# A change to a kernel

A Trainium2 kernel in raw Bass. Each change is traced through the code before it is run; then its result is given, and at the end why.

## The inputs

From the reference program:

~~~python
kernel_name = 'mk_adaln_attn_ffn_d1_seqx_r4_5d9666'
~~~

The reference program's inputs, by name, type and shape:

~~~text
x: float32 [32, 64, 512]
itok_B_0_7: int32 [32]
itok_B_1_198: int32 [32]
L0_cond_weights: float32 [8, 64, 64]
L0_attn_Wq: float32 [2048, 512]
L0_attn_bq: float32 [2048]
L0_attn_Wk: float32 [512, 512]
L0_attn_bk: float32 [512]
L0_attn_Wv: float32 [512, 512]
L0_attn_bv: float32 [512]
L0_attn_Wo: float32 [512, 2048]
L0_cond2_weights: float32 [200, 64, 64]
L0_ffn_Wr: float32 [16, 512]
L0_ffn_br: float32 [16]
L0_ffn_W1: float32 [2048, 512]
L0_ffn_W2: float32 [512, 2048]
~~~

## The kernel

This version passes the check below. Parts that the changes do not touch are left out, as marked.

~~~python
import concourse.bass as bass
from concourse import mybir
from contextlib import ExitStack
F32 = mybir.dt.float32
F16 = mybir.dt.float16
I32 = mybir.dt.int32
U32 = mybir.dt.uint32
ALU = mybir.AluOpType
ACT = mybir.ActivationFunctionType
AX = mybir.AxisListType
B, C, T = 32, 64, 512
H, KVH, D = 16, 4, 128
GQ = H // KVH
NB, TOPK = 16, 4
KC = T // 128
GB = 8
NG = B // GB
TOK = GB * C
NP = GB // 2
DV = D + 1
WS = 32.0
AS = 16.0
EPS = 1e-6
UNDERFLOW = -104.0
SQ_, SA_, SF_ = H + NP, KVH * NP, NP + 6 * NP
A_CR = 8
GS = NG - 1
NT = GS * NP
NS = NT * TOPK + NB - 1
NQ = (NS + 3) // 4
ROWS = NS * 128
NX, NY, NC = 16, 3, 3
D_0 = 6
T_PE = 10
R_OWN, P_OWN = 5 + 2 * NP, 24
ORDER = [(0, 0), (0, 1), (1, 0), (0, 2), (1, 1), (0, 3), (1, 2), (1, 3)]
def same_step(g, h):
    return g > 0 and h in (7, 11)
def seq(layer, g, p):
    return NP * ORDER.index((layer, g)) + p
def adaln_attn_ffn(nc, x_d, i1_d, i2_d, cw_d, cw2_d, wq_d, wk_d, wv_d, wo_d, bq_d, bk_d, bv_d,
                   wr_d, br_d, w1_d, w2_d, x1_d, mask_d, out_d):
    ctx = ExitStack()
    with ctx:
        def sb(name, shape, dt):
            return ctx.enter_context(nc.sbuf_tensor(name, shape, dt))
        def pb(name):
            return ctx.enter_context(nc.psum_tensor(name, [128, 512], F32))
        def sem(name):
            return ctx.enter_context(nc.semaphore(name))
# ... lines 51 to 64 left out
        iota = sb("iota", [128, NB], F32)
        rows = sb("rows", [128, 2, 2 * T], F16)
        xin = sb("xin", [128, 2, T], F32)
        xs = sb("xs", [128, 2, 2, T], F16)
# ... lines 69 to 72 left out
        kvf = sb("kvf", [128, 2, KVH * D], F32)
        kf, vf = kvf[:, 0, :], kvf[:, 1, :]
        sk = sb("sk", [128, 2, 2, KVH * D], F16)
        vsb = sb("vs", [128, 4 * KVH * DV], F16)
        vs = vsb[:].rearrange("p (s a h d) -> p s a h d", s=2, a=2, h=KVH)
        kv = sb("kv", [128, 2, GB, KVH, DV], F16)
        e = sb("e", [128, 2, TOK], F32)
        u = sb("u", [128, 2, TOK], F32)
        sq = sb("sq", [128, 2, 2, GB, GQ // 2, C, 2], F16)
        att = sb("att", [128, 2, 4, 128], F32)
        att16 = sb("att16", [128, 2, 2, 4, 128], F16)
        den = sb("den", [128, 4], F32)
        rden = sb("rden", [128, 4], F32)
        mids = sb("mids", [128, 2 * H * TOK], F16)
        mid_a = mids[:].rearrange("p (q m n) -> p q m n", q=SA_, m=8)
        mid_h = mids[:].rearrange("p (q a t s h) -> p q a t s h", q=SA_, a=2, t=2, h=2)
        xres = sb("xres", [128, 2, T], F32)
        w2flat = (wkv[:].rearrange("p w a k n -> p (w a k n)"),
                  kv[:].rearrange("p a b j d -> p (a b j d)")[:, 0:H * T])
        w2s = tuple(w.rearrange("p (h t) -> p h t", h=H) for w in w2flat)
        hT2 = sk[:].rearrange("p s a (k t) -> p s a k t", k=KC)
        stage = e[:]
        split = u[:].rearrange("p s t -> p (s t)").bitcast(F16).rearrange("p (a k n) -> p a k n", a=2, k=2)
        wstage = mids[:].bitcast(F32).rearrange("p (c n) -> p c n", n=512)
        zeros = sq[:].rearrange("p s a b t c h -> p (s a b t c h)")[:, 0:512]
        turned_rows = (kvf[:, 0, :].bitcast(F16), kvf[:, 1, :].bitcast(F16), rows[:, 0, :], rows[:, 1, :])
        slot = sb("slot", [128, NT, TOPK], U32)
        tri = sb("tri", [128, 128], F16)
        ones = sb("ones", [128, 128], F16)
        id16 = sb("id16", [128, 128], F16)
        tcol = sb("tcol", [128, 1], F32)
        mx = sb("mx", [128, NP], F32)
        pad = sb("pad", [128, 1], F32)
        mask = sb("mask", [128, NP, NB], F16)
        cnt = sb("cnt", [128, 2, NB], F32)
        caps = sb("caps", [128, 5, NB], F32)
        off = sb("off", [128, NB], F32)
        last_page = sb("last_page", [128, 1], F32)
        owner = sb("owner", [128, NB], F32)
        scan = sb("scan", [128, 3, 8 + NB], F32)
        tabf = sb("tabf", [128, 1], F16)
        tab = wr32[0:1, :, :].rearrange("p k n -> p (k n)").bitcast(I32)
        eq = ku[:, 0:128].bitcast(F16).rearrange("p (t k n) -> p t k n", t=NP, k=TOPK)
        prod = ku[:, 128:384].rearrange("p (t k n) -> p t k n", t=NP, k=TOPK)
        pos = ku[:, 384:448].rearrange("p (t n) -> p t n", t=NP)
        over = ku[:, 448:512].rearrange("p (t n) -> p t n", t=NP)
        lg = ku[:, 128:192].rearrange("p (t n) -> p t n", t=NP)
        top = ku[:, 192:224].rearrange("p (t k) -> p t k", t=NP)
        topi = ku[:, 224:256].bitcast(U32).rearrange("p (t k) -> p t k", t=NP)
        topf = ku[:, 256:288].rearrange("p (t k) -> p t k", t=NP)
        need4 = ku[:, 128:192].rearrange("p (t n) -> p t n", t=NP)
        pgs, first1, jump, claim1, claim, delta, grow = (ku[:, 192 + 16 * i:208 + 16 * i] for i in range(7))
        shift = ku[:, 304:368].rearrange("p (t n) -> p t n", t=NP)
        maskT = ku[0:NB, 128:384].bitcast(F16)
        att16s = (att16[:, 0, :, :, :], att16[:, 1, :, :, :],
                  xres[:, 1, :].bitcast(F16).rearrange("p (a t d) -> p a t d", a=2, t=4))
        midf = mids[:].bitcast(F32).rearrange("p (n f) -> p n f", n=SA_)
        xsf = xs[:].rearrange("p s a t -> p (s a t)").bitcast(F32).rearrange("p (s f) -> p s f", s=2)
        skf = sk[:].rearrange("p s a t -> p (s a t)").bitcast(F32).rearrange("p (s f) -> p s f", s=2)
        vsf = vsb[:, 0:2048].bitcast(F32).rearrange("p (s f) -> p s f", s=2)
        att16f = att16[:].rearrange("p s a t d -> p (s a t d)").bitcast(F32).rearrange("p (s f) -> p s f", s=2)
        x1k = (att[:, 0, :, :].rearrange("p t d -> p (t d)"), att[:, 1, :, :].rearrange("p t d -> p (t d)"),
               att16f[:, 0, :], att16f[:, 1, :])
        spare = sq[:].rearrange("p s a b t c h -> p (s a b t c h)")
        xT = tuple(r.rearrange("p (j t) -> p j t", j=8) for r in turned_rows) \
            + tuple(spare[:, 1024 * i:1024 * i + 1024].rearrange("p (j t) -> p j t", j=8) for i in range(8)) \
            + tuple(mid_a[:, NP * c, :, :] for c in range(4))
        eg = e
        hs = u[:].rearrange("p s t -> p (s t)").bitcast(F16).rearrange("p (s a t) -> p s a t", s=2, a=2)
        yb = (skf[:, 0, :], skf[:, 1, :], vsf[:, 0, :], vsf[:, 1, :])
        ed = xin
        hd = wb
        cb = ((midf[:, 1, :], midf[:, 2, :], midf[:, 3, :], midf[:, 5, :], midf[:, 6, :]),
              (midf[:, 7, :], midf[:, 9, :], midf[:, 10, :], midf[:, 11, :], midf[:, 13, :]),
              (midf[:, 14, :], midf[:, 15, :], xsf[:, 0, :], xsf[:, 1, :], xres[:, 0, :]))
        rb = (bk1[:], bv[:], xres[:, 1, :], cb[2][4])
        M_T = NT - len(rb)
        xg_d = nc.dram_tensor("xg_dram", [ROWS, 2 * T], F16, kind="Internal").ap()
        ws_d = nc.dram_tensor("ws_dram", [16, 128, 2, 1024], F16, kind="Internal").ap()
        y_d = nc.dram_tensor("y_dram", [ROWS, T], F32, kind="Internal").ap()
        Q = [pb(f"Q{i}") for i in range(2)]
        F = [pb(f"F{i}") for i in range(2)]
        M = [ctx.enter_context(nc.psum_tensor(f"M{i}", [128, 2, 512], F32)) for i in range(2)]
        YB = (F[1][:], M[0][:, 0, :], M[0][:, 1, :])
        idx_in = [sem(f"idx_in{i}") for i in range(2)]
        bias_in = sem("bias_in")
        consts_in = sem("consts_in")
        pool_consts = sem("pool_consts")
        dve_consts = sem("dve_consts")
        zeros_set = sem("zeros_set")
        act_consts = sem("act_consts")
        w_in = [sem(f"w_in{i}") for i in range(4)]
        w_hi = sem("w_hi")
        w_lo = sem("w_lo")
        st_in = sem("st_in")
        st_hi = sem("st_hi")
        st_lo = sem("st_lo")
        st_out = sem("st_out")
        w1_ld = sem("w1_ld")
        w2_ld = sem("w2_ld")
        x_in = [sem(f"x_in{i}") for i in range(2)]
        x_hi = sem("x_hi")
        x_lo = sem("x_lo")
        cond_done = sem("cond_done")
        hT_hi = sem("hT_hi")
        f_read = sem("f_read")
        k_done = sem("k_done")
        v_done = sem("v_done")
        k_exp = sem("k_exp")
        k_elu = sem("k_elu")
        sk_hi = sem("sk_hi")
        sk_lo = sem("sk_lo")
        vs_hi = sem("vs_hi")
        vs_lo = sem("vs_lo")
        kv_done = sem("kv_done")
        kv_hi = sem("kv_hi")
        q_done = sem("q_done")
        q_free = [sem(f"q_free{i}") for i in range(2)]
        e_ready = sem("e_ready")
        e_hi = sem("e_hi")
        e_free = sem("e_free")
        heads_free = sem("heads_free")
        m_free = sem("m_free")
        att_hi = sem("att_hi")
        att_lo = sem("att_lo")
        turned = [sem(f"turned{i}") for i in range(3)]
        pt_done = sem("pt_done")
        pt_read = sem("pt_read")
        res_x = [sem(f"res_x{i}") for i in range(2)]
        o_free = sem("o_free")
        res_in = [sem(f"res_in{i}") for i in range(2)]
        stored = [sem(f"stored{i}") for i in range(2)]
        pool_late = sem("pool_late")
        hT2_hi = sem("hT2_hi")
        hT2_lo = sem("hT2_lo")
        rows_in = [sem(f"rows_in{i}") for i in range(NP)]
        routed = sem("routed")
        lg_read = sem("lg_read")
        nrm_own = sem("nrm_own")
        rt_own = sem("rt_own")
        masked = sem("masked")
        cummed = sem("cummed")
        placed = sem("placed")
        scat = [sem(f"scat{i}") for i in range(NP)]
        tab_own = sem("tab_own")
        filled = sem("filled")
        state_set = sem("state_set")
        po_own = sem("po_own")
        tab_ps = sem("tab_ps")
        tab_sb = sem("tab_sb")
        x_ld = [sem(f"x_ld{i}") for i in range(NX)]
        w1_done = sem("w1_done")
        g_read = sem("g_read")
        hs_hi = sem("hs_hi")
        hs_lo = sem("hs_lo")
        w2_done = sem("w2_done")
        y_act = sem("y_act")
        y_dve = sem("y_dve")
        y_st = [sem(f"y_st{i}") for i in range(4)]
        got = [sem(f"got{i}") for i in range(NC)]
        sum_own = sem("sum_own")
        summed = sem("summed")
        out_st = [sem(f"out_st{i}") for i in range(NC)]
        r_in = sem("r_in")
        out_act = sem("out_act")
        maskT_ps = sem("maskT_ps")
        maskT_sb = sem("maskT_sb")
        d1_done = sem("d1_done")
        d_read = sem("d_read")
        d_masked = sem("d_masked")
        d_hi = sem("d_hi")
        d_lo = sem("d_lo")
        d2_done = sem("d2_done")
        fin = sem("fin")
        fin_st = sem("fin_st")
        CONDS = [("cond", p, 0) for p in range(NP)]
        KVS = [("kv", p, n) for p in range(NP) for n in range(4)]
        PROJ = [(w, p, 0) for p in range(NP) for w in ("k", "v")]
        STEADY = CONDS + PROJ[:4] + KVS[:4] + PROJ[4:6] + KVS[4:8] + PROJ[6:8] + KVS[8:]
        FIRST = CONDS[:2] + PROJ[:2] + CONDS[2:] + STEADY[6:]
        def bank(order, use):
            kind, p, n = use
            if kind == "kv" and order is FIRST:
                return M[n // 2][:, n % 2, :], 2 + n
            i = {"cond": p % 2, "k": 0, "v": 1, "kv": n % 2}[kind]
            return F[i], i
        def read(order, kind, p, n=0):
            return order.index((kind, p, n)) + 1
        def bank_read(order, kind, p, n=0):
            at = order.index((kind, p, n))
            same = [i for i in range(at) if bank(order, order[i])[1] == bank(order, order[at])[1]]
            return same[-1] + 1 if same else None
        UNITS = [(w, k, 0) for w in range(2) for k in range(0, KC, 2)]
        UNITS += [(2, k, j) for j in range(KVH) for k in range(0, KC, 2)] + [(3, h, 0) for h in range(0, H, 2)]
        W_Q, W_O, W_ALL = 4, 12, 20
        S_1, S_ALL = 8, 16
        def unit_at(v, part):
            w, rows, cols = UNITS[v]
            if w == 3:
                return wb[:, part, rows:rows + 2, :]
            return (wk[:, part, :, :], wv[:, part, :, :], wa[:, part, :, :])[w][:, rows:rows + 2, cols * 512:(cols + 1) * 512]
        def units(g):
            return range(6 * g, min(6 * g + 6, S_ALL))
        PASSES = ((0, 0), (0, 1), (1, 0))
        block = ctx.enter_context(nc.Block())
        @block.sync
        def _(sp):
            for q in stored:
                sp.sem_inc(q, 16)
            sp.dma_start(idx[0:1, 0, :], i1_d.rearrange("(a n) -> a n", a=1)).then_inc(idx_in[0], 16)
            def load_x(layer, g, p):
                n = seq(layer, g, p)
                s = n % 2
                src, w_d, m = (x_d, cw_d, 8) if layer == 0 else (x1_d, cw2_d, 200)
                t = g * GB + 2 * p
                if n >= 2:
                    sp.wait_ge(x_lo, n - 1)
                if layer == 1 and g < GS:
                    sp.wait_ge(stored[s], 16 * (2 * g + p // 2 + 2))
                if layer == 0 or g < GS:
                    sp.dma_start(xin[:, s, :], src[t:t + 2, :, :].rearrange("b c t -> (b c) t")).then_inc(x_in[s], 16)
                if n == 0:
                    sp.wait_ge(idx_in[0], 16)
                    sp.wait_ge(pool_consts, 1)
                for h in range(1 if n < 2 else 2):
                    i = sp.value_load(idx[0:1, layer, t + h:t + h + 1], min_val=0, max_val=m - 1)
                    sp.dma_start(cw[64 * h:64 * h + 64, s, 64 * h:64 * h + 64],
                                 w_d[bass.ds(i, 1), :, :].rearrange("a c d -> (a c) d")).then_inc(x_in[s], 16)
            def load_res(g, p):
                s = p % 2
                t = g * GB + 2 * p
                if g == GS and p == 3:
                    sp.wait_ge(pt_done, 2 * (SA_ - 1 - T_PE))
                else:
                    sp.wait_ge(stored[s], 16 * (2 * g + p // 2 + 1))
                if p == 1:
                    sp.wait_ge(turned[2], 16 * ((SA_ * g + SA_) // 3))
                sp.dma_start(xres[:, s, :], x_d[t:t + 2, :, :].rearrange("b c t -> (b c) t")).then_inc(res_in[s], 16)
            def load_last_res(p):
                t = GS * GB + 2 * p
                sp.wait_ge(x_lo, seq(1, GS - 1, NP - 1) + 1)
                sp.dma_start(xin[:, p - 1, :], x_d[t:t + 2, :, :].rearrange("b c t -> (b c) t")).then_inc(res_x[p - 1], 16)
            def store(g, p):
                s = p % 2
                t = g * GB + 2 * p
                sp.wait_ge(q_free[s], (SQ_ // 2) * g + H // 2 + p // 2 + 2)
                sp.dma_start(x1_d[t:t + 2, :, :].rearrange("b c t -> (b c) t"), xres[:, s, :]).then_inc(stored[s], 16)
            def fill(i0, i1):
                for i in range(i0, i1):
                    sp.dma_start(xg_d.rearrange("(p r) c -> p r c", p=128)[:, i, :], rows[:, 0, :]).then_inc(filled, 16)
            def turn(g, n):
                m = SA_ * g + n
                sp.wait_ge(att_lo, m + 1)
                if n == 0:
                    sp.wait_ge(o_free, NP * g + 1)
                sp.dma_start_transpose(mid_a[:, n, :, :], att16s[m % 3].rearrange("p a t d -> p (a t d)"))\
                    .then_inc(turned[m % 3], 16)
            def turn_rows(m):
                s, p = m % 2, m % NP
                sp.wait_ge(hT2_lo, m + 1)
                if p < 2:
                    sp.wait_ge(sk_lo, NP * (m // NP + 2))
                    sp.wait_ge(vs_lo, NP * (m // NP + 2))
                elif m < NP:
                    sp.wait_ge(filled, 16 * NS)
                else:
                    sp.wait_ge(scat[p], 64 * (m // NP))
                sp.dma_start_transpose(turned_rows[p].rearrange("p (j t) -> p j t", j=8),
                                       hT2[:, s, :, :, :].rearrange("p a k t -> p (a k t)")).then_inc(rows_in[p], 16)
            def first_body():
                load_x(0, 1, 0)
                load_x(0, 1, 1)
                load_res(0, 0)
                sp.wait_ge(state_set, 1)
                for h in range(7):
                    sp.wait_ge(q_free[h % 2], h // 2 + 2)
                    fill(3 * h, 3 * h + 3)
                for n in range(13):
                    turn(0, n)
                    fill(21 + 2 * n, 23 + 2 * n)
                    if n == 3:
                        load_x(0, 1, 2)
                    if n == 4:
                        load_x(0, 1, 3)
                for n in range(13, 16):
                    turn(0, n)
                load_res(0, 1)
                fill(47, 52)
                store(0, 0)
                load_res(0, 2)
                fill(52, 56)
                store(0, 1)
                load_x(1, 0, 0)
                load_res(0, 3)
                fill(56, 60)
                store(0, 2)
                load_x(1, 0, 1)
                fill(60, NS)
                store(0, 3)
            def rows_part(g):
                load_x(1, g - 1, 2)
                load_x(1, g - 1, 3)
                load_res(g, 0)
                turn_rows(NP * g - 4)
                turn_rows(NP * g - 3)
                if g < GS:
                    load_x(0, g + 1, 0)
                turn_rows(NP * g - 2)
                if g < GS:
                    load_x(0, g + 1, 1)
                turn_rows(NP * g - 1)
            def body(g):
                rows_part(g)
                for n in range(16):
                    turn(g, n)
                    if n == 3:
                        load_x(0, g + 1, 2)
                    if n == 4:
                        load_x(0, g + 1, 3)
                load_res(g, 1)
                store(g, 0)
                load_res(g, 2)
                store(g, 1)
                load_x(1, g, 0)
                load_res(g, 3)
                store(g, 2)
                load_x(1, g, 1)
                store(g, 3)
            def last_body(g):
                rows_part(g)
                for n in range(T_PE):
                    turn(g, n)
                    if n == 3:
                        load_x(1, g, 0)
                    if n == 4:
                        load_x(1, g, 1)
                    if n in (6, 7):
                        load_last_res(n - 5)
                for t in range(8):
                    load_slots(t)
                load_res(g, 3)
                for t in range(8, 12):
                    load_slots(t)
                load_x(1, g, 2)
                load_x(1, g, 3)
                for t in range(12, NX):
                    load_slots(t)
            def load_weights(q):
                w, rows_, cols = UNITS[2 * q]
                w_d = (wk_d, wv_d, wq_d, wo_d)[w]
                if q >= 4:
                    sp.wait_ge(w_lo, 2 * (q - 3))
                sp.dma_start(wstage[:, 4 * (q % 4):4 * (q % 4) + 4, :],
                             w_d[rows_ * 128:(rows_ + 4) * 128, cols * 512:(cols + 1) * 512]
                             .rearrange("(k p) n -> p k n", p=128)).then_inc(w_in[q % 4], 16)
            load_x(0, 0, 0)
            load_x(0, 0, 1)
            load_weights(1)
            for n, (b_sb, b_d) in enumerate(((bk1, bk_d), (bv, bv_d))):
                sp.dma_start(b_sb[:], b_d.rearrange("(a n) -> a n", a=1).to_broadcast([128, 512])).then_inc(bias_in, 16)
                load_x(0, 0, 2 + n)
            sp.dma_start(bq[:], bq_d).then_inc(consts_in, 16)
            sp.dma_start(brb[:], br_d.rearrange("(a n) -> a n", a=1).to_broadcast([128, NB])).then_inc(consts_in, 16)
            sp.dma_start(wr32[:], wr_d.rearrange("(k p) n -> p k n", p=128)).then_inc(consts_in, 16)
            for q in range(2, 10):
                load_weights(q)
            sp.dma_start(idx[0:1, 1, :], i2_d.rearrange("(a n) -> a n", a=1)).then_inc(idx_in[1], 16)
            sp.wait_ge(idx_in[1], 16)
            def load_slots(t):
                if t == 0:
                    for q in scat:
                        sp.wait_ge(q, 64 * GS)
                elif t == 4:
                    sp.wait_ge(heads_free, SA_ * NG + A_CR)
                elif t == 12:
                    sp.wait_ge(o_free, NP * GS + 2)
                elif t >= NX:
                    sp.wait_ge(w1_done, (t - NX) // 4 + 1)
                sp.dma_start_transpose(xT[t % NX], xg_d[128 * t:128 * t + 128, :]).then_inc(x_ld[t % NX], 16)
            def store_slots(t):
                if t % 2 == 0:
                    sp.wait_ge(y_act, t // 2 + 1)
                else:
                    sp.wait_ge(y_dve, t // 2 + 1)
                sp.dma_start(y_d[128 * t:128 * t + 128, :], yb[t % 4]).then_inc(y_st[t % 4], 16)
            def store_dense(p):
                sp.wait_ge(fin, p + 1)
                t = GS * GB + 2 * p
                sp.dma_start(out_d[t:t + 2, :, :].rearrange("b c t -> (b c) t"), x1k[p]).then_inc(fin_st, 16)
            first_body()
            for g in range(1, NG - 1):
                body(g)
            last_body(NG - 1)
            for q in range(NQ + 1):
                if 0 < q <= NQ - NX // 4:
                    for t in range(4 * q + NX - 4, min(4 * q + NX, NS)):
                        load_slots(t)
                if q:
                    for t in range(4 * q - 4, min(4 * q, NS)):
                        store_slots(t)
            for p in range(NP):
                store_dense(p)
            sp.wait_ge(fin_st, 16 * NP)
            for c in range(NC):
                sp.wait_ge(out_st[c], 16 * ((M_T - 1 - c + NC - 1) // NC))
            sp.wait_ge(out_act, 16 * (NT - M_T + 1))
        @block.gpsimd
        def _(pool):
            pool.memset(cw[:], 0.0).then_inc(pool_consts, 1)
            pool.memset(ones[:], 1.0).then_inc(pool_consts, 1)
            pool.iota(iota[:], pattern=[[1, NB]], base=0, channel_multiplier=0,
                      allow_small_or_imprecise_dtypes=True).then_inc(pool_consts, 1)
            pool.wait_ge(pool_consts, 3)
            pool.iota(tcol[:], pattern=[[0, 1]], base=0, channel_multiplier=1,
                      allow_small_or_imprecise_dtypes=True).then_inc(pool_consts, 1)
            def late_consts():
                pool.affine_select(out=id16[:], in_=ones[:], compare_op=ALU.is_equal, fill=0.0, base=0,
                                   pattern=[[1, 128]], channel_multiplier=-1).then_inc(pool_late, 1)
                pool.affine_select(out=tri[:], in_=ones[:], compare_op=ALU.is_gt, fill=0.0, base=0,
                                   pattern=[[1, 128]], channel_multiplier=-1).then_inc(pool_late, 1)
                pool.iota(off[:], pattern=[[128, NB]], base=0, channel_multiplier=0,
                          allow_small_or_imprecise_dtypes=True).then_inc(pool_late, 1)
                pool.affine_select(out=owner[:], in_=iota[:], compare_op=ALU.is_equal, fill=0.0, base=0,
                                   pattern=[[1, NB]], channel_multiplier=-1).then_inc(pool_late, 1)
            def x_split(layer, g, p):
                n = seq(layer, g, p)
                s = n % 2
                pool.wait_ge(x_hi, n + 1)
                pool.tensor_tensor(xs[:, s, 1, :], x1k[p] if (layer, g) == (1, GS) else xin[:, s, :], xs[:, s, 0, :], ALU.subtract)
                pool.tensor_tensor(cws[:, s, 1, :], cw[:, s, :], cws[:, s, 0, :], ALU.subtract).then_inc(x_lo, 1)
            def kv_split(g, p):
                s = p % 2
                pool.wait_ge(sk_hi, g * NP + p + 1)
                pool.tensor_tensor(sk[:, s, 1, :], kf, sk[:, s, 0, :], ALU.subtract).then_inc(sk_lo, 1)
                pool.wait_ge(vs_hi, g * NP + p + 1)
                pool.tensor_tensor(vs[:, s, 1, :, 0:D], vf.rearrange("p (h d) -> p h d", h=KVH),
                                   vs[:, s, 0, :, 0:D], ALU.subtract).then_inc(vs_lo, 1)
            def scatter(m):
                p = m % NP
                if m == 0:
                    pool.wait_ge(filled, 16 * NS)
                pool.wait_ge(placed, m // NP + 1)
                pool.wait_ge(rows_in[p], 16 * (m // NP + 1))
                for k in range(TOPK):
                    pool.indirect_dma_start(xg_d, bass.IndirectOffsetOnAxis(ap=slot[:, m, k:k + 1], axis=0),
                                            turned_rows[p], None).then_inc(scat[p], 16)
            for p in range(NP):
                x_split(0, 0, p)
            for p in range(NP):
                kv_split(0, p)
            late_consts()
            for p in range(NP):
                x_split(0, 1, p)
            for p in range(NP):
                kv_split(1, p)
            for g in range(1, NG - 1):
                m = NP * (g - 1)
                for p in range(NP):
                    x_split(1, g - 1, p)
                x_split(0, g + 1, 0)
                x_split(0, g + 1, 1)
                scatter(m)
                x_split(0, g + 1, 2)
                scatter(m + 1)
                x_split(0, g + 1, 3)
                kv_split(g + 1, 0)
                kv_split(g + 1, 1)
                scatter(m + 2)
                scatter(m + 3)
                kv_split(g + 1, 2)
                kv_split(g + 1, 3)
            for p in range(NP):
                x_split(1, GS - 1, p)
            scatter(NT - NP)
            m = SA_ * GS + T_PE - 1
            pool.wait_ge(turned[m % 3], 16 * (m // 3 + 1))
            for m in range(NT - NP + 1, NT):
                scatter(m)
            for p in range(NP):
                x_split(1, GS, p)
            def gather(m):
                c = m % NC
                pages = min(NP * NP * (m // NP + 2), NS)
                for i, q in enumerate(y_st):
                    pool.wait_ge(q, 16 * len(range(i, pages, 4)))
                if m == 0:
                    pool.wait_ge(o_free, NP * NG + 1)
                    pool.wait_ge(q_free[0], (SQ_ // 2) * NG + 1)
                if m < 2 * NP:
                    pool.wait_ge(w1_done, 2 * NP + 1 + m)
                if m >= M_T:
                    pool.wait_ge(summed, m - NC + 1)
                elif m >= NC:
                    pool.wait_ge(out_st[c], 16 * (m // NC))
                for k in range(TOPK):
                    pool.indirect_dma_start(cb[c][k], None, y_d[0:128 * pages, :],
                                            bass.IndirectOffsetOnAxis(ap=slot[:, m, k:k + 1], axis=0)).then_inc(got[c], 16)
                if m < M_T:
                    pool.dma_start(cb[c][4], x1_d[2 * m:2 * m + 2, :, :].rearrange("b c t -> (b c) t")).then_inc(got[c], 16)
            def store_sum(m):
                pool.wait_ge(summed, m + 1)
                pool.dma_start(out_d[2 * m:2 * m + 2, :, :].rearrange("b c t -> (b c) t"), cb[m % NC][4])\
                    .then_inc(out_st[m % NC], 16)
            gather(0)
            for m in range(1, M_T):
                gather(m)
                store_sum(m - 1)
            for m in range(M_T, NT):
                gather(m)
        @block.scalar
        def _(act):
            act.wait_ge(dve_consts, 1)
            nc.scalar.activation(bq1[:, 0:1], negone[:], ACT.Exp)
            act.wait_ge(idx_in[0], 16)
            act.wait_ge(pool_consts, 1)
            for p in range(2):
                i = act.value_load(idx[0:1, 0, 2 * p + 1:2 * p + 2], min_val=0, max_val=7)
                act.dma_start(cw[64:128, p, 64:128], cw_d[bass.ds(i, 1), :, :].rearrange("a c d -> (a c) d"))\
                    .then_inc(x_in[p], 16)
            act.dma_start(wstage[:, 0:4, :], wk_d.rearrange("(k p) n -> p k n", p=128)).then_inc(w_in[0], 16)
            def constants():
                act.wait_ge(consts_in, 48)
                act.wait_ge(dve_consts, 3)
                nc.scalar.activation(bq1[:], bq[:], ACT.Identity, bias=1.0).then_inc(act_consts, 1)
                nc.scalar.activation(wr[:, 0, :, :], wr32[:], ACT.Copy).then_inc(act_consts, 1)
            def x_high(layer, g, p):
                n = seq(layer, g, p)
                s = n % 2
                if (layer, g) == (1, GS):
                    act.wait_ge(x_in[s], 48 * ((seq(1, GS, 0) // 2)) + 32 * (p // 2 + 1))
                    act.wait_ge(q_free[s], (SQ_ // 2) * g + H // 2 + p // 2 + 2)
                else:
                    act.wait_ge(x_in[s], 48 * (n // 2 + 1))
                if n >= 2:
                    act.wait_ge(cond_done, n - 1)
                nc.scalar.activation(xs[:, s, 0, :], x1k[p] if (layer, g) == (1, GS) else xin[:, s, :], ACT.Copy)
                nc.scalar.activation(cws[:, s, 0, :], cw[:, s, :], ACT.Copy).then_inc(x_hi, 1)
            def cond_high(g, p):
                act.wait_ge(cond_done, seq(0, g, p) + 1)
                if g:
                    act.wait_ge(q_done, H * g)
                nc.scalar.activation(hT[:, 0, :, p * 128:(p + 1) * 128], F[p % 2][:].rearrange("p (k n) -> p k n", k=KC),
                                     ACT.Copy).then_inc(hT_hi, 1)
            def cond2_high(m):
                s = m % 2
                act.wait_ge(cond_done, seq(1, m // NP, m % NP) + 1)
                if m % NP >= 2:
                    act.wait_ge(routed, m - 1)
                    act.wait_ge(rows_in[m % NP - 2], 16 * (m // NP + 1))
                nc.scalar.activation(hT2[:, s, 0, :, :], F[0][:].rearrange("p (k n) -> p k n", k=KC),
                                     ACT.Copy).then_inc(hT2_hi, 1)
            def cond3_high(p):
                act.wait_ge(cond_done, seq(1, GS, p) + 1)
                nc.scalar.activation(hT[:, 0, :, p * 128:(p + 1) * 128], F[0][:].rearrange("p (k n) -> p k n", k=KC),
                                     ACT.Copy).then_inc(hT2_hi, 1)
            def mask_high():
                act.wait_ge(maskT_ps, 1)
                nc.scalar.activation(maskT, F[0][0:NB, :], ACT.Copy).then_inc(maskT_sb, 1)
            def k_expo(g, p, f, order=STEADY):
                act.wait_ge(f_read, f + read(order, "k", p))
                if g or p:
                    act.wait_ge(sk_lo, g * NP + p)
                if g >= 2 and p == 0:
                    act.wait_ge(scat[0], 64 * (g - 1))
                nc.scalar.activation(kf, ku[:], ACT.Exp, bias=negone[:]).then_inc(k_exp, 1)
            def k_high(g, p):
                s = p % 2
                act.wait_ge(k_elu, g * NP + p + 1)
                if g or p >= 2:
                    act.wait_ge(kv_done, 4 * (g * NP + p - 1))
                if g >= 2 and p < 2:
                    act.wait_ge(routed, NP * (g - 1))
                    act.wait_ge(rows_in[2 + p], 16 * (g - 1))
                nc.scalar.activation(sk[:, s, 0, :], kf, ACT.Copy).then_inc(sk_hi, 1)
            def v_high(g, p, f, order=STEADY):
                s = p % 2
                act.wait_ge(f_read, f + read(order, "v", p))
                nc.scalar.activation(vs[:, s, 0, :, 0:D], vf.rearrange("p (h d) -> p h d", h=KVH),
                                     ACT.Copy).then_inc(vs_hi, 1)
            def kvprod_high(g, p, order=STEADY, n0=0, n1=4):
                for n in range(n0, n1):
                    jj, b = n // 2, n % 2
                    act.wait_ge(kv_done, 4 * (g * NP + p) + n + 1)
                    act.wait_ge(heads_free, SA_ * g + A_CR)
                    nc.scalar.activation(kv[:, 0, 2 * p + b, 2 * jj:2 * jj + 2, :],
                                         bank(order, ("kv", p, n))[0][:, 0:2 * DV].rearrange("p (j d) -> p j d", j=2), ACT.Copy).then_inc(kv_hi, 1)
            def q_read(g, h):
                s = h % 2
                act.wait_ge(q_done, H * g + h + 1)
                act.wait_ge(e_free, H * g + h + 1)
                nc.scalar.activation(e[:, s, :], Q[s][:], ACT.Exp, bias=bq[:, h:h + 1], scale=1.0 / WS)
                nc.scalar.activation(u[:, s, :], Q[s][:], ACT.Identity, bias=bq1[:, h:h + 1],
                                     scale=1.0 / WS).then_inc(q_free[s], 1)
            def q_high(g, h):
                act.wait_ge(e_ready, H * g + h + 1)
                act.wait_ge(heads_free, SA_ * g + 4 * (h // GQ) - 4 + A_CR)
                nc.scalar.activation(sq[:, (h // GQ) % 2, 0, :, h % GQ // 2, :, h % 2],
                                     e[:, h % 2, :].rearrange("p (b s) -> p b s", b=GB), ACT.Copy).then_inc(e_hi, 1)
# ... lines 671 to 680 left out
            def turn_high(n):
                act.wait_ge(pt_done, 2 * (n - T_PE) + 1)
                nc.scalar.activation(mid_a[:, n, 0:4, :], F[1][:].rearrange("p (k n) -> p k n", k=KC),
                                     ACT.Copy).then_inc(pt_read, 1)
            def fetch(v):
                if v == 6 * (v // 6):
                    act.wait_ge(e_free, H * (v // 6 + 1) + 2)
                else:
                    act.wait_ge(st_lo, v)
                w_d, r, cols = (w1_d, 2 * (v % 2), v // 2) if v < S_1 else (w2_d, 2 * (v - S_1), 0)
                act.dma_start(stage, w_d[r * 128:(r + 2) * 128, cols * 512:(cols + 1) * 512]
                              .rearrange("(k p) n -> p k n", p=128)).then_inc(st_in, 16)
            def split_high(v):
                act.wait_ge(st_in, 16 * (v + 1))
                if v != 6 * (v // 6):
                    act.wait_ge(st_out, 16 * v)
                nc.scalar.activation(split[:, 0, :, :], stage, ACT.Copy, scale=WS).then_inc(st_hi, 1)
            def keep(v):
                act.wait_ge(st_lo, v + 1)
                act.dma_start(ws_d[v, :, :, :], split.rearrange("p a k n -> p a (k n)")).then_inc(st_out, 16)
                if v + 1 in units(v // 6):
                    fetch(v + 1)
            def load_w1(c):
                for v in (2 * c, 2 * c + 1):
                    for a in range(2):
                        act.dma_start(wa[:, a, 2 * (v % 2):2 * (v % 2) + 2, 512 * c:512 * c + 512],
                                      ws_d[v, :, a, :].rearrange("p (k n) -> p k n", k=2)).then_inc(w1_ld, 16)
# ... lines 708 to 818 left out
            def weight_high(v0, v1):
                for v in range(v0, v1):
                    act.wait_ge(w_in[v // 2 % 4], 16 * (v // 8 + 1))
                    c = 2 * v % 16
                    nc.scalar.activation(unit_at(v, 0), wstage[:, c:c + 2, :], ACT.Copy, scale=WS).then_inc(w_hi, 1)
# ... lines 824 to 866 left out
            def y_evict(t):
                act.wait_ge(w2_done, t + 1)
                if t >= 4:
                    act.wait_ge(y_st[t % 4], 16 * (t // 4))
                nc.scalar.activation(yb[t % 4], YB[t % NY], ACT.Copy, scale=1.0 / WS).then_inc(y_act, 1)
            def dense_high(i):
                act.wait_ge(d_masked, i + 1)
                if i == 0:
                    act.wait_ge(o_free, NP * NG + 1)
                nc.scalar.activation(hd[:, 0, i, :], ed[:, i % 2, :], ACT.Copy).then_inc(d_hi, 1)
            def dense_gelu(i):
                act.wait_ge(d1_done, i + 1)
                if i >= 2:
                    act.wait_ge(d_lo, i - 1)
                nc.scalar.activation(ed[:, i % 2, :], Q[i % 2][:], ACT.Gelu, bias=zero[:], scale=1.0 / WS).then_inc(d_read, 1)
            def dense(i):
                if 1 <= i <= NB:
                    dense_high(i - 1)
                if i < NB:
                    dense_gelu(i)
            for q in range(NQ + 1):
# ... lines 888 to 902 left out
                if q >= D_0:
                    dense(2 * (q - D_0))
            act.wait_ge(q_free[1], (SQ_ // 2) * NG + 1)
            act.wait_ge(out_st[2], 16 * 2)
            for m in range(M_T, NT):
# ... lines 908 to 913 left out
        def _(dve):
            ctx.enter_context(nc.allow_low_precision(reason="whole numbers, exact in these types"))
            for q in q_free:
                dve.sem_inc(q, 1)
            dve.sem_inc(e_free, 2)
# ... lines 919 to 925 left out
            last.then_inc(dve_consts, 1)
            nc.vector.memset(rows[:, 0, :], 0.0).then_inc(state_set, 1)
            nc.vector.memset(cnt[:], 0.0)
            for k in range(5):
                nc.vector.memset(caps[:, k, :], 128.0 * k)
            nc.vector.memset(last_page[:], NB - 1.0)
            nc.vector.memset(scan[:], 0.0).then_inc(state_set, 1)
            def bias_one():
                dve.wait_ge(bias_in, 32)
                nc.vector.tensor_scalar(bk1[:], bk1[:], 1.0, None, ALU.add).then_inc(dve_consts, 1)
                dve.wait_ge(dve_consts, 4)
            def router_low():
                dve.wait_ge(act_consts, 2)
                nc.vector.tensor_tensor(wr[:, 1, :, :], wr32[:], wr[:, 0, :, :], ALU.subtract).then_inc(dve_consts, 1)
            def cond_low(g, p):
                dve.wait_ge(hT_hi, g * NP + p + 1)
                nc.vector.tensor_tensor(hT[:, 1, :, p * 128:(p + 1) * 128], F[p % 2][:].rearrange("p (k n) -> p k n", k=KC),
                                        hT[:, 0, :, p * 128:(p + 1) * 128], ALU.subtract).then_inc(f_read, 1)
            def cond2_low(m):
                s = m % 2
                dve.wait_ge(hT2_hi, m + 1)
                nc.vector.tensor_tensor(hT2[:, s, 1, :, :], F[0][:].rearrange("p (k n) -> p k n", k=KC),
                                        hT2[:, s, 0, :, :], ALU.subtract).then_inc(hT2_lo, 1)
            def cond3_low(p):
                dve.wait_ge(hT2_hi, NT + p + 1)
                nc.vector.tensor_tensor(hT[:, 1, :, p * 128:(p + 1) * 128], F[0][:].rearrange("p (k n) -> p k n", k=KC),
                                        hT[:, 0, :, p * 128:(p + 1) * 128], ALU.subtract).then_inc(hT2_lo, 1)
            def k_bias(g, p):
                dve.wait_ge(k_done, g * NP + p + 1)
                if g >= 2 and p == 0:
                    dve.wait_ge(placed, g - 1)
                nc.vector.scalar_tensor_tensor(out=ku[:], in0=F[0][:], scalar=1.0 / WS, in1=bk1[:],
                                               op0=ALU.mult, op1=ALU.add).then_inc(f_read, 1)
# ... lines 959 to 966 left out
            def k_max(g, p):
                dve.wait_ge(k_exp, g * NP + p + 1)
                nc.vector.scalar_tensor_tensor(out=kf, in0=kf, scalar=1.0, in1=ku[:],
                                               op0=ALU.min, op1=ALU.max).then_inc(k_elu, 1)
            def kvprod_low(g, p, order=STEADY, n0=0, n1=4):
                for n in range(n0, n1):
                    jj, b = n // 2, n % 2
                    dve.wait_ge(kv_hi, 4 * (g * NP + p) + n + 1)
                    nc.vector.tensor_tensor(kv[:, 1, 2 * p + b, 2 * jj:2 * jj + 2, :],
                                            bank(order, ("kv", p, n))[0][:, 0:2 * DV].rearrange("p (j d) -> p j d", j=2),
                                            kv[:, 0, 2 * p + b, 2 * jj:2 * jj + 2, :], ALU.subtract).then_inc(f_read, 1)
            def q_max(g, h):
                s = h % 2
                dve.wait_ge(q_free[s], (SQ_ // 2) * g + h // 2 + 2)
                nc.vector.scalar_tensor_tensor(out=e[:, s, :], in0=e[:, s, :], scalar=1.0, in1=u[:, s, :],
                                               op0=ALU.min, op1=ALU.max).then_inc(e_ready, 1)
            def q_low(g, h):
                dve.wait_ge(e_hi, H * g + h + 1)
                nc.vector.tensor_tensor(sq[:, (h // GQ) % 2, 1, :, h % GQ // 2, :, h % 2],
                                        e[:, h % 2, :].rearrange("p (b s) -> p b s", b=GB),
                                        sq[:, (h // GQ) % 2, 0, :, h % GQ // 2, :, h % 2], ALU.subtract).then_inc(e_free, 1)
# ... lines 988 to 1000 left out
            def att_low(g, n):
                s = n % 2
                dve.wait_ge(att_hi, SA_ * g + n + 1)
                a16 = att16s[(SA_ * g + n) % 3]
                nc.vector.tensor_tensor(a16[:, 1, :, :], att[:, s, :, :], a16[:, 0, :, :], ALU.subtract).then_inc(att_lo, 1)
            def add_res(g, p):
# ... lines 1007 to 1020 left out
                nc.vector.scalar_tensor_tensor(out=x1k[p] if g == GS else xres[:, s, :], in0=Q[s][:],
                                               scalar=1.0 / (WS * AS),
                                               in1=xin[:, p - 1, :] if g == GS and p in (1, 2) else xres[:, s, :],
                                               op0=ALU.mult, op1=ALU.add).then_inc(q_free[s], 1)
            def route(gg):
                at = R_OWN * gg
# ... lines 1027 to 1113 left out
            def page_blocks():
                dve.wait_ge(po_own, P_OWN * GS)
                nc.vector.tensor_reduce(tabf[0:NS, :], owner[0:NS, :], AX.X, ALU.add).then_inc(tab_own, 1)
            def table():
                dve.wait_ge(tab_ps, 1)
                nc.vector.tensor_copy(tab[:, 0:NS], F[1][0:1, 256:256 + NS]).then_inc(tab_sb, 1)
            def turn_low(n):
                dve.wait_ge(pt_done, 2 * (n - T_PE) + 2)
                nc.vector.tensor_copy(mid_a[:, n, 4:8, :], F[1][:].rearrange("p (k n) -> p k n", k=KC)).then_inc(pt_read, 1)
            def split_low(v):
                dve.wait_ge(st_hi, v + 1)
                nc.vector.scalar_tensor_tensor(out=split[:, 1, :, :], in0=stage, scalar=WS,
                                               in1=split[:, 0, :, :], op0=ALU.mult, op1=ALU.subtract).then_inc(st_lo, 1)
# ... lines 1127 to 1220 left out
            def weight_low(v0, v1):
                for v in range(v0, v1):
                    dve.wait_ge(w_hi, v + 1)
                    c = 2 * v % 16
                    nc.vector.scalar_tensor_tensor(out=unit_at(v, 1), in0=wstage[:, c:c + 2, :], scalar=WS,
                                                   in1=unit_at(v, 0), op0=ALU.mult, op1=ALU.subtract).then_inc(w_lo, 1)
# ... lines 1227 to 1251 left out
            dve.wait_ge(pool_late, 4)
            dve.wait_ge(state_set, 2)
            for g in range(NG - 1):
                body(g)
            last_body(NG - 1)
            def gelu_low(q):
                s = q % 2
                dve.wait_ge(hs_hi, q + 1)
                nc.vector.tensor_tensor(hs[:, s, 1, :], eg[:, s, :], hs[:, s, 0, :], ALU.subtract).then_inc(hs_lo, 1)
            def y_evict(t):
                dve.wait_ge(w2_done, t + 1)
                if t >= 4:
                    dve.wait_ge(y_st[t % 4], 16 * (t // 4))
                nc.vector.tensor_scalar(yb[t % 4], YB[t % NY], 1.0 / WS, None, ALU.mult).then_inc(y_dve, 1)
            def dense_low(i):
                dve.wait_ge(d_hi, i + 1)
                nc.vector.tensor_tensor(hd[:, 1, i, :], ed[:, i % 2, :], hd[:, 0, i, :], ALU.subtract).then_inc(d_lo, 1)
            def dense_mask(i):
                s = i % 2
                dve.wait_ge(d_read, i + 1)
                nc.vector.tensor_tensor(ed[:, s, :], ed[:, s, :], F[0][:], ALU.mult).then_inc(d_masked, 1)
            def dense(i):
                if 1 <= i <= NB:
                    dense_low(i - 1)
                if i < NB:
                    dense_mask(i)
            def finish_dense(p):
                dve.wait_ge(d2_done, p + 1)
                nc.vector.scalar_tensor_tensor(out=x1k[p], in0=Q[p % 2][:], scalar=1.0 / WS, in1=x1k[p],
                                               op0=ALU.mult, op1=ALU.add).then_inc(fin, 1)
# ... lines 1282 to 1294 left out
            for q in range(NQ + 1):
# ... lines 1296 to 1299 left out
                if q < NQ:
                    gelu_low(q)
                if q and 4 * q - 1 < NS:
                    y_evict(4 * q - 1)
                if q == 0:
# ... lines 1305 to 1322 left out
        def _(pe):
            pe.sem_inc(heads_free, A_CR)
            pe.sem_inc(o_free, 1)
            def product(out, lhs, rhs, k, n):
                for q, (a, b) in enumerate(PASSES):
                    last = nc.tensor.matmul(out, lhs(a), rhs(b), start=(k == 0 and q == 0),
                                            stop=(k == n - 1 and q == len(PASSES) - 1))
                return last
# ... lines 1331 to 1357 left out
            def router(m):
                s, p = m % 2, m % NP
                pe.wait_ge(hT2_lo, m + 1)
                for k in range(KC):
                    last = product(F[1][:, p * NB:(p + 1) * NB], lambda a: hT2[:, s, a, k, :], lambda b: wr[:, b, k, :], k, KC)
                last.then_inc(routed, 1)
            def dense_router():
                pe.wait_ge(hT2_lo, NT + NP)
                for p in range(NP):
                    for k in range(KC):
                        last = product(F[0][:, p * NB:(p + 1) * NB], lambda a: hT[:, a, k, p * 128:(p + 1) * 128],
                                       lambda b: wr[:, b, k, :], k, KC)
                    last.then_inc(routed, 1)
            def turn_mask():
                pe.wait_ge(masked, GS + 1)
                for p in range(NP):
                    last = nc.tensor.matmul(F[0][0:NB, p * 128:(p + 1) * 128], mask[:, p, :], id16[:], start=True, stop=True)
                last.then_inc(maskT_ps, 1)
# ... lines 1376 to 1388 left out
            def project(g, p, n, f, order=STEADY):
                pe.wait_ge(f_read, f + max(read(order, "cond", p), bank_read(order, "kv"[n], p)))
                for k in range(KC):
                    last = product(F[n][:], lambda a: hT[:, a, k, p * 128:(p + 1) * 128],
                                   lambda b: (wk, wv)[n][:, b, k, :], k, KC)
                last.then_inc((k_done, v_done)[n], 1)
# ... lines 1395 to 1408 left out
            def wide(g, h):
                pe.wait_ge(q_free[h % 2], (SQ_ // 2) * g + h // 2 + 1)
                if h % 4 == 0 and g == 0:
                    pe.wait_ge(w_lo, W_Q + h // 2 + 2)
                for k in range(KC):
                    last = product(Q[h % 2][:], lambda a: wa[:, a, k, h * D:(h + 1) * D], lambda b: hT[:, b, k, :], k, KC)
                last.then_inc(q_done, 1)
# ... lines 1416 to 1425 left out
            def output(g, p, c, part=range(4)):
                if c == 0 and 0 in part:
                    pe.wait_ge(q_free[p % 2], (SQ_ // 2) * g + H // 2 + p // 2 + 1)
                if g == 0:
                    pe.wait_ge(w_lo, W_O + 2 * (c + 1))
# ... lines 1431 to 1440 left out
            BETWEEN = {(0, n): (1, n + 1) for n in range(3)}
# ... lines 1442 to 1473 left out
            def turn_table():
                pe.wait_ge(tab_own, 1)
                nc.tensor.matmul(F[1][0:1, 256:256 + NS], tabf[0:NS, :], id16[0:NS, 0:NS],
                                 start=True, stop=True).then_inc(tab_ps, 1)
            def body(g, f):
# ... lines 1479 to 1503 left out
            def turn(n, a):
                if a == 0:
                    pe.wait_ge(att_lo, SA_ * GS + n + 1)
                if n + a > T_PE:
                    pe.wait_ge(pt_read, 2 * (n - T_PE) + a)
                else:
                    pe.wait_ge(tab_sb, 1)
                att16 = att16s[(SA_ * GS + n) % 3]
                for t in range(4):
                    last = nc.tensor.matmul(F[1][:, 128 * t:128 * t + 128], att16[:, a, t, :], id16[:], start=True, stop=True)
                last.then_inc(pt_done, 1)
# ... lines 1515 to 1549 left out
            def start_warm(n):
                for _ in range(n):
                    nc.tensor.matmul(Q[1][:], zeros[:, 0:128], zeros, start=True, stop=True)
# ... lines 1553 to 1578 left out
            def first_page(t):
# ... lines 1580 to 1587 left out
                for k in range(KC):
                    last = product(M[1][:, q % 2, j * 128:(j + 1) * 128], lambda a: wa[:, a, k, bass.ds(expert[t] * 128, 128)],
                                   lambda b: xT[t % NX][:, 4 * b + k, :], k, KC)
                if j == 3 or t == NS - 1:
                    last.then_inc(w1_done, 1)
            def second_page(t):
# ... lines 1594 to 1605 left out
            def dense_first(i, part):
                if 0 in part:
                    if i < 2:
                        pe.wait_ge(q_free[i], (SQ_ // 2) * NG + 1)
                    else:
                        pe.wait_ge(d_read, i - 1)
# ... lines 1612 to 1631 left out
            def dense(i, part=range(4)):
                if i < NB:
                    dense_first(i, part)
                else:
                    dense_second((i - NB) // 4, i % 4, part)
            def beside(q, part):
                if q == 0:
                    output(GS, 3, 2, part)
                elif q > D_0:
                    dense(2 * (q - D_0) - 1, part)
            pe.wait_ge(tab_sb, 1)
            for q in range(NQ + 1):
# ... lines 1644 to 1651 left out
                if q:
                    second_page(4 * q - 4)
                    second_page(4 * q - 3)
                if 4 * q + 3 < NS:
                    first_page(4 * q + 3)
                if q:
                    second_page(4 * q - 2)
                    if 4 * q - 1 < NS:
                        second_page(4 * q - 1)
                if q == 0:
# ... lines 1662 to 1673 left out
_SHAPE = (B, C, T)
def kernel(**inputs):
# ... lines 1676 to 1681 left out
    laid = {
        "x": arr["x"], "i1": arr["itok_B_0_7"], "i2": arr["itok_B_1_198"],
        "cw": arr["L0_cond_weights"], "cw2": arr["L0_cond2_weights"],
        "wq": arr["L0_attn_Wq"].T, "wk": arr["L0_attn_Wk"].T, "wv": arr["L0_attn_Wv"].T, "wo": arr["L0_attn_Wo"].T,
# ... lines 1686 to 1689 left out
    for name, a in laid.items():
        a = _np.ascontiguousarray(a)
        arrays[f"in_{name}_dram"] = a
        args.append(nc.dram_tensor(f"in_{name}_dram", a.shape, _mybir.dt.from_np(a.dtype), kind="ExternalInput").ap())
    args.append(nc.dram_tensor("x1_dram", _SHAPE, _mybir.dt.float32, kind="Internal").ap())
    args.append(nc.dram_tensor("mask_dram", (NB, TOK), _mybir.dt.float16, kind="Internal").ap())
    args.append(nc.dram_tensor("out_0_dram", _SHAPE, _mybir.dt.float32, kind="ExternalOutput").ap())
# ... lines 1697 to 1700 left out
~~~

## The check

Each version is built for the chip and then run in the instruction-level simulator with its race detector on. The run must end, and the outputs must be finite and agree with the reference within bounds. A version can fail by a data race, a semaphore race, a deadlock, NaN or inf, wrong values, a read of memory that it has not written, or a refusal by the build. The simulator fills memory that was never written with NaN and refuses most reads of bytes that still belong to an earlier tile.

## Change 1, to the kernel above

~~~diff
--- before.py
+++ after.py
@@ -343,13 +343,11 @@
                 load_x(0, 1, 0)
                 load_x(0, 1, 1)
                 load_res(0, 0)
-                sp.wait_ge(state_set, 1)
-                for h in range(7):
+                for h in range(6):
                     sp.wait_ge(q_free[h % 2], h // 2 + 2)
-                    fill(3 * h, 3 * h + 3)
+                    fill(26 + 3 * h, 29 + 3 * h)
                 for n in range(13):
                     turn(0, n)
-                    fill(21 + 2 * n, 23 + 2 * n)
                     if n == 3:
                         load_x(0, 1, 2)
                     if n == 4:
@@ -357,7 +355,7 @@
                 for n in range(13, 16):
                     turn(0, n)
                 load_res(0, 1)
-                fill(47, 52)
+                fill(44, 52)
                 store(0, 0)
                 load_res(0, 2)
                 fill(52, 56)
@@ -434,8 +432,17 @@
             sp.dma_start(bq[:], bq_d).then_inc(consts_in, 16)
             sp.dma_start(brb[:], br_d.rearrange("(a n) -> a n", a=1).to_broadcast([128, NB])).then_inc(consts_in, 16)
             sp.dma_start(wr32[:], wr_d.rearrange("(k p) n -> p k n", p=128)).then_inc(consts_in, 16)
-            for q in range(2, 10):
+            for q in range(2, 6):
                 load_weights(q)
+            sp.wait_ge(state_set, 1)
+            fill(0, 4)
+            load_weights(6)
+            fill(4, 10)
+            load_weights(7)
+            fill(10, 20)
+            load_weights(8)
+            load_weights(9)
+            fill(20, 26)
             sp.dma_start(idx[0:1, 1, :], i2_d.rearrange("(a n) -> a n", a=1)).then_inc(idx_in[1], 16)
             sp.wait_ge(idx_in[1], 16)
             def load_slots(t):
~~~

### Trace

1. The diff, hunk by hunk.
- Hunk 1 (`first_body`): `sp.wait_ge(state_set, 1)` goes. The q loop shrinks from `range(7)` to `range(6)` and its fills become `fill(26 + 3 * h, 29 + 3 * h)`. The fill inside the 13-trip turn loop goes. Touched: `rows[:, 0, :]`, `xg_d`, `filled`, `q_free`.
- Hunk 2 (`first_body`): `fill(47, 52)` becomes `fill(44, 52)`.
- Hunk 3 (sync prologue): `range(2, 10)` of `load_weights` is cut at 6. The `state_set` wait comes next, then weights 6 to 9 with fills 0 to 26 among them. Touched: `wstage` (which is `mids`), `w_in`, `filled`.

2. Constants. NG = 4, GS = 3, NP = 4, so NT = 12, NS = 12*4 + 15 = 63, ROWS = 8064, SQ_ = 20, SA_ = 16. `xg_d.rearrange("(p r) c -> p r c", p=128)` gives 63 rows per partition, with i from 0 to 62.

3. Does every page row still get filled exactly once? The prologue covers 0-4, 4-10, 10-20 and 20-26. The loop gives h = 0: 26-29, h = 3: 35-38, h = 5: 41-44. Then come 44-52, 52-56, 56-60 and `fill(60, NS)`, which is 60-63. There is no gap and no overlap, and the total is 63. Before the change the same 63 came from 21 + 26 + 5 + 4 + 4 + 3. Each DMA does `then_inc(filled, 16)`, so `filled` still ends at 1008 = 16*NS, which `scatter` and `turn_rows` require. A missing one would have hung these waits; none is missing.

4. Who writes `rows[:, 0, :]` before the first fill? `nc.vector.memset(rows[:, 0, :], 0.0).then_inc(state_set, 1)` does. The wait has moved ahead of `fill(0, 4)` on the same sync queue, so all later fills in `first_body` also follow it. The second increment of `state_set` is on the `scan` memset, later on the same VectorE queue, which the Trainium skill describes as strict FIFO. Value 1 is therefore the rows memset, and the wait closes the read.

5. Could the earlier `state_set` wait form a cycle? The memset comes near the start of the VectorE stream, after `sem_inc`s and lines 919 to 925, which are left out. The next printed wait is in `bias_one` (`bias_in` 32), whose two DMAs are issued before hunk 3. The DMAs of x, bias, constants and weights 1 to 5 are also already issued, with 0 issued by ScalarE. No printed line makes the memset depend on weights 6 to 9 or on the `idx` load of layer 1. No cycle is visible.

6. Do the weight waits still progress with fills between? `load_weights(4)` waits for `w_lo` 2, 5 for 4, 6 for 6, 7 for 8, 8 for 10, 9 for 12. These are unchanged and in the same order. A fill waits for nothing itself, so it only takes issue time and bandwidth. Unit v's `act.wait_ge(w_in[v // 2 % 4], 16 * (v // 8 + 1))` sees the same increments: `w_in[2]` gets 16 from q = 2, then 32 from q = 6. The fills post to `filled`, a different semaphore, so no count is mixed.

7. Sharing one semaphore among many fills in flight: the Trainium skill's DMA page warns that an intermediate value does not show which transfer has landed. Both consumers of `filled` ask for 16*63, the sum of all of them, which cannot be met until every engine's increment has arrived. The warning does not bite here.

8. Do the destination bytes collide? Fill i writes column-row i of each partition block in `xg_d`. Fills are disjoint by step 3. The other writers are the scatters: `pool.wait_ge(filled, 16 * NS)` stands before m = 0, and later m follow it on the same queue. The readers are `load_slots`, whose t = 0 waits on `scat`. Moving fills earlier leaves these orders intact.

9. Is the source overwritten too soon? `turned_rows[2]` is `rows[:, 0, :]`, first overwritten by `turn_rows(2)`. With p = 2 and m < NP it takes the branch `sp.wait_ge(filled, 16 * NS)`. That covers all the reads.

10. The dropped wait: trip h = 6 waited for `q_free[0]` >= 5. The remaining trips are h = 0: `q_free[0]` >= 2, h = 1: `q_free[1]` >= 2, h = 2: `q_free[0]` >= 3, h = 3: `q_free[1]` >= 3, h = 4: `q_free[0]` >= 4, h = 5: `q_free[1]` >= 4. Did h = 6 protect `turn(0, 0)`? That turn writes `mid_a[:, 0]`, 1024 f16, the same 2048 bytes as `wstage` chunk 0. Its last load is q = 8, read by `weight_high` and `weight_low` for units 16 and 17.

11. `q_free[0]` >= 5 shows that `q_read(0, 6)` is done. That read waits for `e_free` 7, of which 2 are initial, so 5 `q_low`s. It says nothing direct about `w_lo` 18. The line between turn and weights is `sp.wait_ge(att_lo, m + 1)`: `att_low` is on VectorE, as is `weight_low`, which follows `weight_high` by `w_hi`. Where `weight_low(16, ...)` stands against `att_low(0, 0)` is in left-out lines (1127 to 1220). Whichever way they stand, the removed wait is reached through ScalarE's q reads and does not name those units. The same holds for `turn(0, 4)` on chunks of q = 9. One remaining doubt is an indirect order through `q_low(0, 4)`; attention for the first head group needs q heads 0 to 3, and `att_low` comes behind them on VectorE. Nothing printed makes h = 6 the needed order.

12. Other things behind the dropped wait. `att16s[m % 3]` is guarded by the same `att_lo`. `load_x(0, 1, 2)` has n = 6 and waits `x_lo` >= 5 itself. `load_x(0, 1, 3)` waits 6. `load_res(0, 1)` waits `stored[1]` 16 and `turned[2]` 80. `store(0, 0)` waits `q_free[0]` >= 10, stronger than 5. Each carries its own guard.

13. Legality and names. The fill is the same plain fp16 copy on the sync queue, SBUF to DRAM over 128 partitions, in an operand form already in use. `fill` is defined in the sync function above the prologue, and `load_weights` is too. No new buffer is allocated, so space does not change. A plain copy beside a DMA transpose needs nothing, by the Trainium skill's DMA page, and the fills now precede most transposes anyway.

14. Weighing. Coverage, counts, source initialisation and source reuse all close. The riskiest new access is the prologue read of `rows[:, 0, :]` by `fill(0, 4)`, closed by `sp.wait_ge(state_set, 1)` just above it. The small residue is the dropped h = 6 wait, whose role for `mids` rests on left-out placement, with `att_lo` as the apparent guard. The forecast is a pass.

Verdict before the run: it passes the check (chance of passing: 90 in 100).

### Result

The version passed the check.

## Why change 1 passed

A near version produced NaN or inf:

~~~text
NonfiniteError: xg_dram has 13312 nan elements, 10.15625%
~~~

From that version to this one:

~~~diff
--- before.py
+++ after.py
@@ -216,4 +216,5 @@
         scat = [sem(f"scat{i}") for i in range(NP)]
         tab_own = sem("tab_own")
+        filled = sem("filled")
         state_set = sem("state_set")
         po_own = sem("po_own")
@@ -317,4 +318,7 @@
                 sp.wait_ge(q_free[s], (SQ_ // 2) * g + H // 2 + p // 2 + 2)
                 sp.dma_start(x1_d[t:t + 2, :, :].rearrange("b c t -> (b c) t"), xres[:, s, :]).then_inc(stored[s], 16)
+            def fill(i0, i1):
+                for i in range(i0, i1):
+                    sp.dma_start(xg_d.rearrange("(p r) c -> p r c", p=128)[:, i, :], rows[:, 0, :]).then_inc(filled, 16)
             def turn(g, n):
                 m = SA_ * g + n
@@ -331,5 +335,5 @@
                     sp.wait_ge(vs_lo, NP * (m // NP + 2))
                 elif m < NP:
-                    sp.wait_ge(state_set, 1)
+                    sp.wait_ge(filled, 16 * NS)
                 else:
                     sp.wait_ge(scat[p], 64 * (m // NP))
@@ -340,4 +344,7 @@
                 load_x(0, 1, 1)
                 load_res(0, 0)
+                for h in range(6):
+                    sp.wait_ge(q_free[h % 2], h // 2 + 2)
+                    fill(26 + 3 * h, 29 + 3 * h)
                 for n in range(13):
                     turn(0, n)
@@ -349,11 +356,15 @@
                     turn(0, n)
                 load_res(0, 1)
+                fill(44, 52)
                 store(0, 0)
                 load_res(0, 2)
+                fill(52, 56)
                 store(0, 1)
                 load_x(1, 0, 0)
                 load_res(0, 3)
+                fill(56, 60)
                 store(0, 2)
                 load_x(1, 0, 1)
+                fill(60, NS)
                 store(0, 3)
             def rows_part(g):
@@ -422,6 +433,15 @@
             sp.dma_start(brb[:], br_d.rearrange("(a n) -> a n", a=1).to_broadcast([128, NB])).then_inc(consts_in, 16)
             sp.dma_start(wr32[:], wr_d.rearrange("(k p) n -> p k n", p=128)).then_inc(consts_in, 16)
-            for q in range(2, 10):
+            for q in range(2, 6):
                 load_weights(q)
+            sp.wait_ge(state_set, 1)
+            fill(0, 4)
+            load_weights(6)
+            fill(4, 10)
+            load_weights(7)
+            fill(10, 20)
+            load_weights(8)
+            load_weights(9)
+            fill(20, 26)
             sp.dma_start(idx[0:1, 1, :], i2_d.rearrange("(a n) -> a n", a=1)).then_inc(idx_in[1], 16)
             sp.wait_ge(idx_in[1], 16)
@@ -497,4 +517,6 @@
             def scatter(m):
                 p = m % NP
+                if m == 0:
+                    pool.wait_ge(filled, 16 * NS)
                 pool.wait_ge(placed, m // NP + 1)
                 pool.wait_ge(rows_in[p], 16 * (m // NP + 1))
~~~

The likeliest break was a page row of `xg_d` left without its zeros. The scatters write only the rows named in `slot`; `load_slots` transposes whole pages, `xg_d[128 * t:128 * t + 128, :]`, so unscattered rows are read too. The new ranges 0-26, 26-44, 44-52, 52-56, 56-60 and 60-63 cover all 63 strided rows once, over 128 blocks: 8064 rows. `pool.wait_ge(filled, 16 * NS)` before the first scatter holds every scatter behind all fills (1008).

The near version has no fills. Its message counts 13312 NaN elements, 10.15625%, hence 131072 elements inspected: 128 rows of 1024, the size of one `load_slots` page. 13312 / 1024 is 13 rows; the likely reader is such a transpose, which the message does not name. The differing lines are the `filled` semaphore, `fill`, its calls with the `q_free` and `state_set` waits placed before them, the `load_weights` loop cut at 6 with weights 6 to 9 among the fills, and the `filled` waits in `turn_rows` and `scatter`. The rule comes from the check: memory never written holds NaN.

The moved source read is kept right by `sp.wait_ge(state_set, 1)` before `fill(0, 4)`: the first increment belongs to the memset of `rows[:, 0, :]`. Its later overwrite in `turn_rows(2)` waits for `filled` at `16 * NS`.

The trace in hindsight. Step 3 decided it, with steps 4, 8 and 9 for the zeros, the scatters and the reuse of the source. Recounted: 26 + 18 + 8 + 4 + 4 + 3 = 63, and 16 * 63 = 1008. Step 3 treats a missing fill as a hang and does not name the rows no scatter writes, which the near version exposes. Steps 5 and 11 rested on left-out lines: the VectorE prologue, and where `weight_low` stands against `att_low`. The pass shows no deadlock and no reported race for those in the simulator; the chip was not run.

To carry over. When zero fills of a DRAM buffer are moved among loops, recount that their ranges cover every row that a whole-page load reads, and that the memset of the source precedes the first fill and the full completion count precedes the first scatter.
